# A change to a kernel

A Trainium2 kernel in Tile for eight cores. Each change is traced through the code before it is run; then its result is given, and at the end why.

## The inputs

From the reference program:

~~~python
kernel_name = 'mk_perceiver_d1_seqx_r4_5b818a'
~~~

The reference program's inputs, by name, type and shape, before any split over the cores:

~~~text
x: bfloat16 [2, 256, 256]
ctx_1024: bfloat16 [2, 4096, 256]
L0_xattn_w_q: bfloat16 [256, 1024]
L0_xattn_w_k: bfloat16 [256, 1024]
L0_xattn_w_v: bfloat16 [256, 1024]
L0_xattn_w_o: bfloat16 [1024, 256]
L0_attn_wq: bfloat16 [256, 256]
L0_attn_wk: bfloat16 [256, 256]
L0_attn_wv: bfloat16 [256, 256]
L0_attn_wo: bfloat16 [256, 256]
L0_ffn_Wg: bfloat16 [256, 8]
L0_ffn_bg: bfloat16 [8]
L0_ffn_W1: bfloat16 [8, 256, 256]
L0_ffn_b1: bfloat16 [8, 256]
L0_ffn_W2: bfloat16 [8, 256, 256]
L0_ffn_b2: bfloat16 [8, 256]
~~~

## The kernel

This version passes the check below.

~~~python
import numpy as np
import ml_dtypes
import concourse.bass as bass
import concourse.tile as tile
from concourse import mybir
BF = mybir.dt.bfloat16
F32 = mybir.dt.float32
AF = mybir.ActivationFunctionType
ALU = mybir.AluOpType
AX = mybir.AxisListType
ENG = mybir.EngineType
GROUPS = [list(range(8))]
EPS = 1e-5
BIG = 2.0**100
def input_shard_spec():
    return {}
def kernel(tc, ins, outs):
    nc = tc.nc
    x, ctx = ins["x"], ins["ctx_1024"]
    out = outs[0]
    with (
        tc.sbuf_pool(name="const", bufs=1) as cp,
        tc.sbuf_pool(name="big", bufs=1) as bp,
        tc.sbuf_pool(name="work", bufs=2) as wp,
        tc.sbuf_pool(name="probs", bufs=4) as prp,
    ):
        xs = cp.tile([128, 4, 256], BF, name="xs")
        xt = x[:, :, :].rearrange("b (t p) d -> p (b t) d", p=128)
        ctxT = bp.tile([128, 2, 8192], BF, name="ctxT")
        def load_ctx(c):
            nc.sync.dma_start_transpose(
                out=ctxT[:, :, c * 512 : (c + 1) * 512],
                in_=ctx[c // 8, (c % 8) * 512 : (c % 8 + 1) * 512, :],
            )
        pid = nc.scalar.partition_id()
        nc.sync.dma_start(out=xs[:, 0:2, :], in_=xt[:, 0:2, :])
        load_ctx(0)
        nc.sync.dma_start(out=xs[:, 2:4, :], in_=xt[:, 2:4, :])
        for c in range(1, 16):
            load_ctx(c)
        ident_d = nc.inline_tensor(np.eye(128, dtype=ml_dtypes.bfloat16))
        ident = cp.tile([128, 128], BF, name="ident")
        nc.gpsimd.dma_start(out=ident[:], in_=ident_d[:, :])
        wq = cp.tile([128, 2, 128], BF, name="wq")
        wk = cp.tile([128, 2, 128], BF, name="wk")
        wv = cp.tile([128, 2, 128], BF, name="wv")
        for w_t, w_d in ((wk, "L0_xattn_w_k"), (wq, "L0_xattn_w_q"), (wv, "L0_xattn_w_v")):
            nc.scalar.dma_start(
                out=w_t[:],
                in_=ins[w_d][:, bass.ds(pid * 128, 128)].rearrange("(t p) n -> p t n", p=128),
            )
        x_own = cp.tile([128, 256], BF, name="x_own")
        xv = x[:, :, :].rearrange("b (t q) d -> (b t) q d", q=128)
        for h in range(2):
            for s in range(4):
                nc.scalar.dma_start(
                    out=x_own[h * 64 + s * 16 : h * 64 + (s + 1) * 16, :], in_=xv[s, bass.ds(pid * 16, 16), :]
                )
        pw = cp.tile([128, 2], F32, name="pw")
        nc.vector.memset(pw[:], -0.5)
        eps_t = cp.tile([128, 1], F32, name="eps_t")
        nc.vector.memset(eps_t[:], EPS)
        va = bp.tile([128, 64, 2, 65], BF, name="va")
        nc.gpsimd.memset(va[:, :, :, 64:65], 1.0)
        half_np = np.zeros((128, 8), dtype=np.float32)
        half_np[:64, 0:5] = (1.0, 1.0, 0.0, 0.0, 1.0)
        half_np[64:, 0:5] = (-4.0, 4.0, 2.0, 2.0, 0.0)
        half_d = nc.inline_tensor(half_np)
        hc = cp.tile([128, 8], F32, name="hc")
        nc.gpsimd.dma_start(out=hc[:], in_=half_d[:, :])
        ramp_d = nc.inline_tensor(np.tile(np.arange(8, dtype=np.float32), (64, 1)))
        ramp = cp.tile([64, 8], F32, name="ramp")
        nc.gpsimd.dma_start(out=ramp[:], in_=ramp_d[:, :])
        wg = cp.tile([128, 2, 8], BF, name="wg")
        nc.gpsimd.dma_start(out=wg[:], in_=ins["L0_ffn_Wg"][:, :].rearrange("(t p) e -> p t e", p=128))
        bg = cp.tile([1, 8], BF, name="bg")
        nc.gpsimd.dma_start(out=bg[:], in_=ins["L0_ffn_bg"][:].rearrange("(o e) -> o e", o=1))
        ones1 = cp.tile([1, 64], BF, name="ones1")
        nc.gpsimd.memset(ones1[:], 1.0)
        wn = bp.tile([128, 3, 2, 256], BF, name="wn")
        wo1 = bp.tile([128, 8, 256], BF, name="wo1")
        w1 = bp.tile([128, 16, 256], BF, name="w1")
        w2 = bp.tile([128, 16, 256], BF, name="w2")
        maskb = bp.tile([16, 8, 256], BF, name="maskb")
        b2x = bp.tile([16, 256], BF, name="b2x")
        mask_np = np.zeros((16, 8, 256), dtype=ml_dtypes.bfloat16)
        for e in range(8):
            mask_np[e, e, :] = BIG
        mask_d = nc.inline_tensor(mask_np)
        def after(c, dst):
            nc.gpsimd.tensor_copy(dst, ctxT[: dst.shape[0], 0, c * 512 : c * 512 + 1])
        after(5, wn[:, 0, 0, 0:1])
        for i, n in enumerate(("L0_attn_wq", "L0_attn_wk", "L0_attn_wv")):
            nc.gpsimd.dma_start(out=wn[:, i], in_=ins[n][:, :].rearrange("(t p) d -> p t d", p=128))
        after(14, wo1[:, 0, 0:1])
        nc.gpsimd.dma_start(out=wo1[:], in_=ins["L0_xattn_w_o"][:, :].rearrange("(r p) n -> p r n", p=128))
        after(15, w1[:, 0, 0:1])
        nc.gpsimd.dma_start(out=w1[:], in_=ins["L0_ffn_W1"][:, :, :].rearrange("e (t p) i -> p (e t) i", p=128))
        after(15, w2[:, 0, 0:1])
        nc.gpsimd.dma_start(out=w2[:], in_=ins["L0_ffn_W2"][:, :, :].rearrange("e (t p) i -> p (e t) i", p=128))
        after(15, maskb[:, 0, 0:1])
        nc.gpsimd.dma_start(out=maskb[0:8], in_=mask_d[0:8])
        for e in range(8):
            nc.gpsimd.dma_start(out=maskb[8:16, e, :], in_=ins["L0_ffn_b1"][:, :])
        nc.gpsimd.dma_start(out=b2x[0:8], in_=mask_d[8:16, 0, :])
        nc.gpsimd.dma_start(out=b2x[8:16], in_=ins["L0_ffn_b2"][:, :])
        oT = cp.tile([128, 8, 4, 16], BF, name="oT")
        wqkvT = bp.tile([128, 2, 768], BF, name="wqkvT")
        woT = bp.tile([128, 2, 256], BF, name="woT")
        xc = cp.tile([64, 256], F32, name="xc")
        with tc.psum_pool(name="acc", bufs=1) as accp, tc.psum_pool(name="ps", bufs=3) as pp:
            qT = cp.tile([128, 512], BF, name="qT")
            kT = bp.tile([128, 8192], BF, name="kT")
            xnT = cp.tile([128, 4, 2, 128], BF, name="xnT")
            def queries(b):
                st = wp.tile([128, 2, 6], F32, name="st")
                mv = wp.tile([128, 2, 2], F32, name="mv")
                rs = wp.tile([128, 2], F32, name="rs")
                xn = wp.tile([128, 2, 256], BF, name="xn")
                for t in range(2):
                    nc.vector.bn_stats(st[:, t, :], xs[:, 2 * b + t, :])
                for t in range(2):
                    nc.vector.bn_aggr(mv[:, t, :], st[:, t, :])
                nc.gpsimd.tensor_scalar(rs[:].rearrange("p (t o) -> p t o", o=1), mv[:, :, 1:2], EPS, None, ALU.add)
                nc.gpsimd.tensor_tensor(rs[:], rs[:], pw[:], ALU.pow)
                tp = pp.tile([128, 4, 128], BF, name="tp", tag="sc")
                for t in range(2):
                    nc.vector.tensor_scalar(
                        xn[:, t, :], xs[:, 2 * b + t, :], mv[:, t, 0:1], rs[:, t : t + 1], ALU.subtract, ALU.mult
                    )
                    for d in range(2):
                        nc.tensor.transpose(tp[:, 2 * t + d, :], xn[:, t, d * 128 : (d + 1) * 128], ident[:])
                nc.vector.tensor_copy(xnT[:, 2 * b : 2 * b + 2, :, :], tp[:].rearrange("p (t d) n -> p t d n", t=2))
                qp = pp.tile([128, 256], F32, name="qp", tag="sc")
                for d in range(2):
                    nc.tensor.matmul(qp[:], wq[:, d, :], xnT[:, 2 * b : 2 * b + 2, d, :], start=d == 0, stop=d == 1)
                nc.vector.tensor_copy(qT[:, b * 256 : (b + 1) * 256], qp[:])
            def proj(c):
                kv = pp.tile([128, 2, 512], F32, name="kv", tag="sc")
                sl = slice(c * 512, (c + 1) * 512)
                for d in range(2):
                    nc.tensor.matmul(kv[:, 0, :], wk[:, d, :], ctxT[:, d, sl], start=d == 0, stop=d == 1)
                for t in range(4):
                    for d in range(2):
                        nc.tensor.matmul(
                            kv[:, 1, t * 128 : (t + 1) * 128],
                            ctxT[:, d, c * 512 + t * 128 : c * 512 + (t + 1) * 128],
                            wv[:, d, :],
                            start=d == 0,
                            stop=d == 1,
                        )
                nc.vector.tensor_copy(kT[:, sl], kv[:, 0, :])
                nc.vector.tensor_copy(
                    va[:, c * 4 : (c + 1) * 4, :, 0:64],
                    kv[:, 1, :].rearrange("p (t h e) -> p t h e", t=4, h=2),
                )
            def scores(i):
                b = i // 16
                sc = pp.tile([128, 2, 2, 256], F32, name="sc", tag="sc")
                for t in range(2):
                    k0 = (2 * i + t) * 128
                    for h in range(2):
                        nc.tensor.matmul(
                            sc[:, h, t, :],
                            kT[64 * h : 64 * h + 64, k0 : k0 + 128],
                            qT[64 * h : 64 * h + 64, b * 256 : (b + 1) * 256],
                            start=True,
                            stop=True,
                        )
                pr = prp.tile([128, 2, 2, 256], BF, name="pr")
                nc.scalar.activation(pr[:], sc[:], AF.Exp, scale=0.125)
                return pr
            o_ps = [accp.tile([128, 2, 2, 65], F32, name=f"o_ps{b}") for b in range(2)]
            def attend(i, pr):
                b = i // 16
                for t in range(2):
                    kt = 2 * i + t
                    for qt in range(2):
                        for h in range(2):
                            nc.tensor.matmul(
                                o_ps[b][:, qt, h, :],
                                pr[:, h, t, qt * 128 : (qt + 1) * 128],
                                va[:, kt, h, :],
                                start=(kt % 32 == 0 and qt == 0 and h == 0),
                                stop=kt % 32 == 31,
                                skip_group_check=True,
                            )
            def finish(b):
                rl = wp.tile([128, 2, 2, 1], F32, name="rl")
                on = wp.tile([128, 2, 2, 64], BF, name="on")
                nc.vector.reciprocal(rl[:], o_ps[b][:, :, :, 64:65])
                nc.vector.tensor_tensor(on[:], o_ps[b][:, :, :, 0:64], rl[:].to_broadcast([128, 2, 2, 64]), ALU.mult)
                ot = pp.tile([128, 2, 128], BF, name="ot", tag="sc")
                for t in range(2):
                    nc.tensor.transpose(ot[:, t, :], on[:, t, :, :], ident[:])
                nc.vector.tensor_copy(
                    oT[:, :, 2 * b : 2 * b + 2, :].rearrange("p s t q -> p t s q"),
                    ot[:].rearrange("p t (s q) -> p t s q", s=8),
                )
            wc = bp.tile([128, 3, 2, 256], BF, name="wc")
            scratch = nc.dram_tensor("wc_rows", [768, 256], BF)
            def centre(i):
                for t in range(2):
                    st = wp.tile([128, 6], F32, name="wst")
                    mv = wp.tile([128, 2], F32, name="wmv")
                    nc.vector.bn_stats(st[:], wn[:, i, t, :])
                    nc.vector.bn_aggr(mv[:], st[:])
                    nc.vector.tensor_scalar(wc[:, i, t, :], wn[:, i, t, :], mv[:, 0:1], None, ALU.subtract)
                nc.sync.dma_start(
                    out=scratch[i * 256 : (i + 1) * 256, :].rearrange("(t p) d -> p t d", p=128), in_=wc[:, i]
                )
                nc.sync.dma_start_transpose(
                    out=wqkvT[:, :, i * 256 : (i + 1) * 256], in_=scratch[i * 256 : (i + 1) * 256, :]
                )
            with tc.manual_schedule(engines={ENG.PE, ENG.Activation, ENG.DVE}):
                proj(0)
                queries(0)
                prev = []
                for c in range(16):
                    if c + 1 < 16:
                        proj(c + 1)
                    cur = [(2 * c, scores(2 * c)), (2 * c + 1, scores(2 * c + 1))]
                    for i, pr in prev:
                        attend(i, pr)
                    if c == 2:
                        queries(1)
                    if c in (5, 6, 7):
                        centre(c - 5)
                    if c == 10:
                        st = wp.tile([64, 6], F32, name="xst")
                        mv = wp.tile([64, 2], F32, name="xmv")
                        nc.vector.bn_stats(st[:], x_own[0:64, :])
                        nc.vector.bn_aggr(mv[:], st[:])
                        nc.vector.tensor_scalar(xc[:], x_own[0:64, :], mv[:, 0:1], None, ALU.subtract)
                    if c == 9:
                        finish(0)
                    prev = cur
                for i, pr in prev:
                    attend(i, pr)
                finish(1)
            nc.sync.dma_start_transpose(out=woT[:], in_=ins["L0_attn_wo"][:, :])
        g1 = cp.tile([128, 8, 64], BF, name="g1")
        with tc.collective(replica_groups=GROUPS, shared_outs=[g1[:]], sems=1) as cc:
            inc = cc.remote_dma_broadcast_einops(
                g1[:], oT[:].rearrange("p s t q -> p s (t q)"), remote_sem=cc.sems[0], rearrange="R p S f -> S p R f"
            )
            cc.wait_inc(cc.sems[0], inc, acquire=[g1[:]])
        with tc.psum_pool(name="unit", bufs=3) as up, tc.psum_pool(name="misc", bufs=2) as mp:
            def transpose_64(src, name, copy):
                ps = mp.tile([128, 2, 64], BF, name=name + "_ps", tag="m")
                for d in range(2):
                    nc.tensor.transpose(ps[:, d, :], src[:, d * 128 : (d + 1) * 128], ident[0:64, 0:64])
                t = wp.tile([128, 2, 64], BF, name=name)
                copy(t[:], ps[:])
                return t
            x1p = mp.tile([128, 256], F32, name="x1p", tag="m")
            for r in range(8):
                for h in range(2):
                    nc.tensor.matmul(
                        x1p[64 * h : 64 * h + 64, :], g1[:, r, :], wo1[:, r, :], start=r == 0, stop=r == 7, skip_group_check=True
                    )
            x1c = cp.tile([64, 256], BF, name="x1c")
            nc.vector.tensor_tensor(x1c[:], x1p[0:64, :], xc[:], ALU.add)
            x1 = cp.tile([128, 256], F32, name="x1")
            nc.vector.tensor_tensor(x1[:], x1p[:], x_own[:], ALU.add)
            x1T = transpose_64(x1c, "x1T", nc.scalar.copy)
            st1 = wp.tile([128, 6], F32, name="st1")
            mv1 = wp.tile([128, 2], F32, name="mv1")
            rstd = wp.tile([128, 1], F32, name="rstd")
            nc.vector.bn_stats(st1[:], x1[:])
            nc.vector.bn_aggr(mv1[:], st1[:])
            nc.scalar.activation(rstd[:], mv1[:, 1:2], AF.Sqrt, bias=eps_t[:])
            nc.vector.reciprocal(rstd[:], rstd[:])
            rs0 = wp.tile([128, 1], F32, name="rs0")
            nc.vector.tensor_tensor(rs0[:], rstd[:], hc[:, 0:1], ALU.mult)
            qk = mp.tile([128, 256], F32, name="qk", tag="m")
            for d in range(2):
                for h in range(2):
                    nc.tensor.matmul(
                        qk[64 * h : 64 * h + 64, :],
                        x1T[:, d, :],
                        wqkvT[:, d, h * 256 : (h + 1) * 256],
                        start=d == 0,
                        stop=d == 1,
                        skip_group_check=True,
                    )
            vp = mp.tile([64, 256], F32, name="vp", tag="m")
            for d in range(2):
                nc.tensor.matmul(vp[:], x1T[:, d, :], wqkvT[:, d, 512:768], start=d == 0, stop=d == 1)
            sq = wp.tile([128, 256], F32, name="sq")
            nc.scalar.activation(sq[:], qk[:], AF.Square, scale=rstd[:])
            vn = cp.tile([64, 8, 2, 17], BF, name="vn")
            nc.gpsimd.memset(vn[:, :, :, 16:17], 1.0)
            nc.scalar.mul(vn[:, :, :, 0:16], vp[:].rearrange("p (s j e) -> p s j e", s=8, j=2), rstd[0:64, :])
            nrm = wp.tile([128, 16], F32, name="nrm")
            nc.vector.tensor_reduce(nrm[:], sq[:].rearrange("p (h e) -> p h e", e=16), AX.X, ALU.add)
            beta = wp.tile([128, 16], F32, name="beta")
            coef = wp.tile([128, 16], F32, name="coef")
            nc.vector.tensor_scalar(beta[:], nrm[:], -1.0, None, ALU.add)
            nc.vector.reciprocal(beta[:], beta[:])
            nc.vector.tensor_scalar(coef[:], beta[:], rs0[:], None, ALU.mult)
            aug = cp.tile([128, 4, 8, 16], BF, name="aug")
            nc.gpsimd.memset(aug[:], 0.0)
            bview = beta[:].rearrange("p (s j o) -> p j s o", j=2, o=1)
            for j in range(2):
                nc.vector.tensor_tensor(
                    aug[:, 2 * j, :, :],
                    qk[:].rearrange("p (s j e) -> p j s e", s=8, j=2)[:, j],
                    coef[:].rearrange("p (s j o) -> p j s o", j=2, o=1)[:, j].to_broadcast([128, 8, 16]),
                    ALU.mult,
                )
            nc.gpsimd.tensor_scalar(aug[:, 1::2, :, 0:1], bview, hc[:, 1:2], hc[:, 2:3], ALU.mult, ALU.add)
            nc.gpsimd.tensor_scalar(aug[:, 1::2, :, 1:2], bview, hc[:, 3:4], hc[:, 4:5], ALU.mult, ALU.add)
            at = mp.tile([128, 4, 128], BF, name="at", tag="m")
            for g in range(4):
                nc.tensor.transpose(at[:, g, :], aug[:, g, :, :], ident[:])
            augT = cp.tile([128, 4, 128], BF, name="augT")
            nc.vector.tensor_copy(augT[:], at[:])
            d2 = cp.tile([64, 8, 128], BF, name="d2")
            v2 = cp.tile([128, 4, 34], BF, name="v2")
            with tc.collective(replica_groups=GROUPS, shared_outs=[d2[:], v2[:]], sems=2) as cc:
                inc0 = cc.remote_dma_broadcast_einops(
                    v2[:],
                    vn[:].rearrange("p s j e -> p s (j e)"),
                    remote_sem=cc.sems[0],
                    rearrange="R (s p) S e -> S (R p) s e",
                    sizes={"p": 16},
                )
                inc1 = cc.remote_dma_broadcast_einops(
                    d2[:], augT[:], remote_sem=cc.sems[1], rearrange="R (S p) g e -> S (g p) R e", sizes={"p": 16}
                )
                cc.wait_inc(cc.sems[0], inc0, acquire=[v2[:]])
                cc.wait_inc(cc.sems[1], inc1, acquire=[d2[:]])
            d2v = d2[:].rearrange("p r (c b t q) -> p c b t r q", c=2, b=2, t=2)
            k2 = cp.tile([64, 2, 2, 8, 16], BF, name="k2")
            for b in range(2):
                nc.vector.tensor_copy(k2[:, b], d2v[:, 1, b])
            o2 = mp.tile([128, 4, 2, 17], F32, name="o2", tag="m")
            wgt = {}
            for b in range(2):
                for j in range(2):
                    u = up.tile([128, 2, 256], F32, name="u", tag="u")
                    for t in range(2):
                        nc.tensor.matmul(
                            u[:, t, :],
                            k2[32 * j : 32 * j + 32, b, t, :, :],
                            d2v[32 * j : 32 * j + 32, 0, b],
                            start=True,
                            stop=True,
                        )
                    uf = u[:].rearrange("p t q -> p (t q)")
                    r = bp.tile([128, 512], F32, name=f"r{b}{j}")
                    ss = bp.tile([128, 512], F32, name=f"ss{b}{j}")
                    w = bp.tile([128, 2, 2, 128], BF, name=f"w{b}{j}")
                    if 2 * b + j < 3:
                        nc.scalar.activation(r[:], uf, AF.Relu)
                    else:
                        nc.vector.tensor_scalar(r[:], uf, 0.0, None, ALU.max)
                    nc.vector.scalar_tensor_tensor(ss[:], r[:], 2.0, r[:], ALU.add, ALU.mult)
                    nc.scalar.activation(ss[:], ss[:], AF.Sqrt)
                    nc.vector.scalar_tensor_tensor(
                        w[:].rearrange("p t a q -> p (t a q)"), r[:], 1.0, ss[:], ALU.add, ALU.subtract
                    )
                    wgt[b, j] = w
            for b in range(2):
                for j in range(2):
                    for tq in range(2):
                        for tk in range(2):
                            nc.tensor.matmul(
                                o2[:, 2 * b + tq, j, :],
                                wgt[b, j][:, tk, tq, :],
                                v2[:, 2 * b + tk, j * 17 : (j + 1) * 17],
                                start=tk == 0,
                                stop=tk == 1,
                            )
            r2 = wp.tile([128, 4, 2, 1], F32, name="r2")
            on2 = cp.tile([128, 4, 32], BF, name="on2")
            nc.vector.reciprocal(r2[:], o2[:, :, :, 16:17])
            nc.vector.tensor_tensor(
                on2[:].rearrange("p s (j e) -> p s j e", j=2),
                o2[:, :, :, 0:16],
                r2[:].to_broadcast([128, 4, 2, 16]),
                ALU.mult,
            )
            d3 = cp.tile([64, 8, 32], BF, name="d3")
            with tc.collective(replica_groups=GROUPS, shared_outs=[d3[:]], sems=1) as cc:
                inc = cc.remote_dma_broadcast_einops(
                    d3[:], on2[:], remote_sem=cc.sems[0], rearrange="R (S p) s e -> S (s p) R e", sizes={"p": 16}
                )
                cc.wait_inc(cc.sems[0], inc, acquire=[d3[:]])
            d3T = transpose_64(d3[:].rearrange("p r e -> p (r e)"), "d3T", nc.vector.tensor_copy)
            x2p = mp.tile([128, 256], F32, name="x2p", tag="m")
            for d in range(2):
                for h in range(2):
                    nc.tensor.matmul(
                        x2p[64 * h : 64 * h + 64, :], d3T[:, d, :], woT[:, d, :], start=d == 0, stop=d == 1, skip_group_check=True
                    )
            x2 = cp.tile([128, 256], F32, name="x2")
            nc.vector.tensor_tensor(x2[:], x2p[:], x1[:], ALU.add)
            st2 = wp.tile([64, 6], F32, name="st2")
            mv2 = wp.tile([64, 2], F32, name="mv2")
            sd2 = wp.tile([64, 1], F32, name="sd2")
            xn2 = wp.tile([64, 256], BF, name="xn2")
            nc.vector.bn_stats(st2[:], x2[0:64, :])
            nc.vector.bn_aggr(mv2[:], st2[:])
            nc.scalar.activation(sd2[:], mv2[:, 1:2], AF.Sqrt, bias=eps_t[0:64, :])
            nc.vector.reciprocal(sd2[:], sd2[:])
            nc.vector.tensor_scalar(xn2[:], x2[0:64, :], mv2[:, 0:1], sd2[:], ALU.subtract, ALU.mult)
            xn2T = transpose_64(xn2, "xn2T", nc.vector.tensor_copy)
            with tc.manual_schedule(engines={ENG.PE}):
                lg = mp.tile([64, 8], F32, name="lg", tag="m")
                for d in range(2):
                    nc.tensor.matmul(lg[:], xn2T[:, d, :], wg[:, d, :], start=d == 0, stop=False)
                nc.tensor.matmul(lg[:], ones1[:], bg[:], start=False, stop=True)
                lgs = wp.tile([64, 8], F32, name="lgs")
                nc.vector.tensor_copy(lgs[:], lg[:])
                m8 = wp.tile([64, 8], F32, name="m8")
                i8 = wp.tile([64, 8], mybir.dt.uint32, name="i8")
                nc.vector.max(m8[:], lgs[:])
                nc.vector.max_index(i8[:], m8[:], lgs[:])
                idx = wp.tile([64, 1], F32, name="idx")
                nc.vector.tensor_copy(idx[:], i8[:, 0:1])
                oh = wp.tile([64, 2, 8], BF, name="oh")
                nc.vector.tensor_scalar(oh[:, 1, :], ramp[:], idx[:], None, ALU.is_equal)
                nc.vector.tensor_scalar(oh[:, 0, :], ramp[:], idx[:], -1.0, ALU.not_equal, ALU.mult)
                hps = [up.tile([128, 8, 64], F32, name=f"hp{q}", tag="u") for q in range(2)]
                for e in range(8):
                    for it in range(2):
                        k = 2 * e + it
                        for d in range(2):
                            nc.tensor.matmul(
                                hps[k // 8][:, k % 8, :],
                                w1[:, 2 * e + d, it * 128 : (it + 1) * 128],
                                xn2T[:, d, :],
                                start=k % 8 == 0 and d == 0,
                                stop=False,
                                skip_group_check=True,
                            )
                ohp = mp.tile([16, 64], BF, name="ohp", tag="m")
                nc.tensor.transpose(ohp[:], oh[:].rearrange("p a e -> p (a e)"), ident[0:64, 0:64])
                ohT = wp.tile([16, 64], BF, name="ohT")
                nc.vector.tensor_copy(ohT[:], ohp[:])
                hT = [cp.tile([128, 8, 64], BF, name=f"hT{q}") for q in range(2)]
                for k in range(16):
                    nc.tensor.matmul(
                        hps[k // 8][:, k % 8, :],
                        maskb[:, k // 2, (k % 2) * 128 : (k % 2 + 1) * 128],
                        ohT[:],
                        start=False,
                        stop=True,
                        skip_group_check=True,
                    )
                    if k % 8 == 7:
                        nc.scalar.activation(hT[k // 8][:], hps[k // 8][:], AF.Gelu)
                x2h = cp.tile([128, 128], F32, name="x2h")
                nc.gpsimd.tensor_copy(x2h[0:64, :], x2[0:64, 0:128])
                nc.gpsimd.tensor_copy(x2h[64:128, :], x2[64:128, 128:256])
                y = mp.tile([128, 128], F32, name="y", tag="m")
                for h in range(2):
                    nc.tensor.matmul(
                        y[64 * h : 64 * h + 64, :], ohT[:], b2x[:, h * 128 : (h + 1) * 128], start=True, stop=False, skip_group_check=True
                    )
                for k in range(16):
                    for h in range(2):
                        nc.tensor.matmul(
                            y[64 * h : 64 * h + 64, :],
                            hT[k // 8][:, k % 8, :],
                            w2[:, k, h * 128 : (h + 1) * 128],
                            start=False,
                            stop=k == 15,
                            skip_group_check=True,
                        )
            yo = cp.tile([128, 128], BF, name="yo")
            nc.vector.tensor_tensor(yo[:], y[:], x2h[:], ALU.add)
            fin = cp.tile([128, 8, 128], BF, name="fin")
            with tc.collective(replica_groups=GROUPS, shared_outs=[fin[:]], sems=1) as cc:
                inc = cc.remote_dma_broadcast_einops(
                    fin[:], yo[:], remote_sem=cc.sems[0], repeat="R (t p) f -> S (R p) t f", sizes={"p": 16}
                )
                cc.wait_inc(cc.sems[0], inc, acquire=[fin[:]])
            for h in range(2):
                (nc.sync, nc.scalar)[h].dma_start(
                    out=out[:, :, h * 128 : (h + 1) * 128].rearrange("b (t p) d -> p (b t) d", p=128),
                    in_=fin[:, 4 * h : 4 * h + 4, :],
                )
~~~

## The check

Each version is built for the chip and then run in the instruction-level simulator with its race detector on. The run must end, and the outputs must be finite and agree with the reference within bounds. A version can fail by a data race, a semaphore race, a deadlock, NaN or inf, wrong values, a read of memory that it has not written, or a refusal by the build. The simulator fills memory that was never written with NaN and refuses most reads of bytes that still belong to an earlier tile. Tile gives a tile its slot at its first write; tiles of one tag take their slots in the order in which the code first writes them, while other ready work may be reordered; a deadlock over slots is found when the kernel is built.

## Change 1, to the kernel above

~~~diff
--- before.py
+++ after.py
@@ -56,27 +56,12 @@
                 nc.scalar.dma_start(
                     out=x_own[h * 64 + s * 16 : h * 64 + (s + 1) * 16, :], in_=xv[s, bass.ds(pid * 16, 16), :]
                 )
-        pw = cp.tile([128, 2], F32, name="pw")
+        pw = cp.tile([128, 4], F32, name="pw")
         nc.vector.memset(pw[:], -0.5)
         eps_t = cp.tile([128, 1], F32, name="eps_t")
         nc.vector.memset(eps_t[:], EPS)
         va = bp.tile([128, 64, 2, 65], BF, name="va")
         nc.gpsimd.memset(va[:, :, :, 64:65], 1.0)
-        half_np = np.zeros((128, 8), dtype=np.float32)
-        half_np[:64, 0:5] = (1.0, 1.0, 0.0, 0.0, 1.0)
-        half_np[64:, 0:5] = (-4.0, 4.0, 2.0, 2.0, 0.0)
-        half_d = nc.inline_tensor(half_np)
-        hc = cp.tile([128, 8], F32, name="hc")
-        nc.gpsimd.dma_start(out=hc[:], in_=half_d[:, :])
-        ramp_d = nc.inline_tensor(np.tile(np.arange(8, dtype=np.float32), (64, 1)))
-        ramp = cp.tile([64, 8], F32, name="ramp")
-        nc.gpsimd.dma_start(out=ramp[:], in_=ramp_d[:, :])
-        wg = cp.tile([128, 2, 8], BF, name="wg")
-        nc.gpsimd.dma_start(out=wg[:], in_=ins["L0_ffn_Wg"][:, :].rearrange("(t p) e -> p t e", p=128))
-        bg = cp.tile([1, 8], BF, name="bg")
-        nc.gpsimd.dma_start(out=bg[:], in_=ins["L0_ffn_bg"][:].rearrange("(o e) -> o e", o=1))
-        ones1 = cp.tile([1, 64], BF, name="ones1")
-        nc.gpsimd.memset(ones1[:], 1.0)
         wn = bp.tile([128, 3, 2, 256], BF, name="wn")
         wo1 = bp.tile([128, 8, 256], BF, name="wo1")
         w1 = bp.tile([128, 16, 256], BF, name="w1")
@@ -89,70 +74,61 @@
         mask_d = nc.inline_tensor(mask_np)
         def after(c, dst):
             nc.gpsimd.tensor_copy(dst, ctxT[: dst.shape[0], 0, c * 512 : c * 512 + 1])
-        after(5, wn[:, 0, 0, 0:1])
-        for i, n in enumerate(("L0_attn_wq", "L0_attn_wk", "L0_attn_wv")):
-            nc.gpsimd.dma_start(out=wn[:, i], in_=ins[n][:, :].rearrange("(t p) d -> p t d", p=128))
-        after(14, wo1[:, 0, 0:1])
-        nc.gpsimd.dma_start(out=wo1[:], in_=ins["L0_xattn_w_o"][:, :].rearrange("(r p) n -> p r n", p=128))
-        after(15, w1[:, 0, 0:1])
-        nc.gpsimd.dma_start(out=w1[:], in_=ins["L0_ffn_W1"][:, :, :].rearrange("e (t p) i -> p (e t) i", p=128))
-        after(15, w2[:, 0, 0:1])
-        nc.gpsimd.dma_start(out=w2[:], in_=ins["L0_ffn_W2"][:, :, :].rearrange("e (t p) i -> p (e t) i", p=128))
-        after(15, maskb[:, 0, 0:1])
-        nc.gpsimd.dma_start(out=maskb[0:8], in_=mask_d[0:8])
-        for e in range(8):
-            nc.gpsimd.dma_start(out=maskb[8:16, e, :], in_=ins["L0_ffn_b1"][:, :])
-        nc.gpsimd.dma_start(out=b2x[0:8], in_=mask_d[8:16, 0, :])
-        nc.gpsimd.dma_start(out=b2x[8:16], in_=ins["L0_ffn_b2"][:, :])
         oT = cp.tile([128, 8, 4, 16], BF, name="oT")
         wqkvT = bp.tile([128, 2, 768], BF, name="wqkvT")
         woT = bp.tile([128, 2, 256], BF, name="woT")
         xc = cp.tile([64, 256], F32, name="xc")
-        with tc.psum_pool(name="acc", bufs=1) as accp, tc.psum_pool(name="ps", bufs=3) as pp:
+        with (
+            tc.psum_pool(name="acc", bufs=1) as accp,
+            tc.psum_pool(name="ps", bufs=2) as pp,
+        ):
             qT = cp.tile([128, 512], BF, name="qT")
             kT = bp.tile([128, 8192], BF, name="kT")
             xnT = cp.tile([128, 4, 2, 128], BF, name="xnT")
-            def queries(b):
+            xn = cp.tile([128, 4, 256], BF, name="xn")
+            def normalise(b):
                 st = wp.tile([128, 2, 6], F32, name="st")
                 mv = wp.tile([128, 2, 2], F32, name="mv")
                 rs = wp.tile([128, 2], F32, name="rs")
-                xn = wp.tile([128, 2, 256], BF, name="xn")
                 for t in range(2):
                     nc.vector.bn_stats(st[:, t, :], xs[:, 2 * b + t, :])
                 for t in range(2):
                     nc.vector.bn_aggr(mv[:, t, :], st[:, t, :])
                 nc.gpsimd.tensor_scalar(rs[:].rearrange("p (t o) -> p t o", o=1), mv[:, :, 1:2], EPS, None, ALU.add)
-                nc.gpsimd.tensor_tensor(rs[:], rs[:], pw[:], ALU.pow)
-                tp = pp.tile([128, 4, 128], BF, name="tp", tag="sc")
+                nc.gpsimd.tensor_tensor(rs[:], rs[:], pw[:, 0:2], ALU.pow)
                 for t in range(2):
                     nc.vector.tensor_scalar(
-                        xn[:, t, :], xs[:, 2 * b + t, :], mv[:, t, 0:1], rs[:, t : t + 1], ALU.subtract, ALU.mult
-                    )
+                        xn[:, 2 * b + t, :], xs[:, 2 * b + t, :], mv[:, t, 0:1], rs[:, t : t + 1], ALU.subtract, ALU.mult
+                    )
+            def queries(b):
+                tp = accp.tile([128, 4, 128], BF, name="tp", tag="misc")
+                for t in range(2):
                     for d in range(2):
-                        nc.tensor.transpose(tp[:, 2 * t + d, :], xn[:, t, d * 128 : (d + 1) * 128], ident[:])
+                        nc.tensor.transpose(tp[:, 2 * t + d, :], xn[:, 2 * b + t, d * 128 : (d + 1) * 128], ident[:])
                 nc.vector.tensor_copy(xnT[:, 2 * b : 2 * b + 2, :, :], tp[:].rearrange("p (t d) n -> p t d n", t=2))
-                qp = pp.tile([128, 256], F32, name="qp", tag="sc")
+                qp = accp.tile([128, 256], F32, name="qp", tag="misc")
                 for d in range(2):
                     nc.tensor.matmul(qp[:], wq[:, d, :], xnT[:, 2 * b : 2 * b + 2, d, :], start=d == 0, stop=d == 1)
                 nc.vector.tensor_copy(qT[:, b * 256 : (b + 1) * 256], qp[:])
-            def proj(c):
-                kv = pp.tile([128, 2, 512], F32, name="kv", tag="sc")
+            def proj_k(c, copy):
+                kp = accp.tile([128, 512], F32, name="kp", tag="kp")
                 sl = slice(c * 512, (c + 1) * 512)
                 for d in range(2):
-                    nc.tensor.matmul(kv[:, 0, :], wk[:, d, :], ctxT[:, d, sl], start=d == 0, stop=d == 1)
+                    nc.tensor.matmul(kp[:], wk[:, d, :], ctxT[:, d, sl], start=d == 0, stop=d == 1)
+                copy(kT[:, sl], kp[:])
+            def proj_v(c):
+                vp = accp.tile([128, 4, 128], F32, name="vp", tag="vp")
                 for t in range(4):
                     for d in range(2):
                         nc.tensor.matmul(
-                            kv[:, 1, t * 128 : (t + 1) * 128],
+                            vp[:, t, :],
                             ctxT[:, d, c * 512 + t * 128 : c * 512 + (t + 1) * 128],
                             wv[:, d, :],
                             start=d == 0,
                             stop=d == 1,
                         )
-                nc.vector.tensor_copy(kT[:, sl], kv[:, 0, :])
                 nc.vector.tensor_copy(
-                    va[:, c * 4 : (c + 1) * 4, :, 0:64],
-                    kv[:, 1, :].rearrange("p (t h e) -> p t h e", t=4, h=2),
+                    va[:, c * 4 : (c + 1) * 4, :, 0:64], vp[:].rearrange("p t (h e) -> p t h e", h=2)
                 )
             def scores(i):
                 b = i // 16
@@ -170,29 +146,32 @@
                 pr = prp.tile([128, 2, 2, 256], BF, name="pr")
                 nc.scalar.activation(pr[:], sc[:], AF.Exp, scale=0.125)
                 return pr
-            o_ps = [accp.tile([128, 2, 2, 65], F32, name=f"o_ps{b}") for b in range(2)]
+            acc = {}
             def attend(i, pr):
                 b = i // 16
+                if i % 16 == 0:
+                    acc[b] = accp.tile([128, 2, 2, 65], F32, name="o_ps", tag="acc")
                 for t in range(2):
                     kt = 2 * i + t
                     for qt in range(2):
                         for h in range(2):
                             nc.tensor.matmul(
-                                o_ps[b][:, qt, h, :],
+                                acc[b][:, qt, h, :],
                                 pr[:, h, t, qt * 128 : (qt + 1) * 128],
                                 va[:, kt, h, :],
                                 start=(kt % 32 == 0 and qt == 0 and h == 0),
                                 stop=kt % 32 == 31,
                                 skip_group_check=True,
                             )
-            def finish(b):
+            on = [cp.tile([128, 2, 2, 64], BF, name=f"on{b}") for b in range(2)]
+            def divide(b):
                 rl = wp.tile([128, 2, 2, 1], F32, name="rl")
-                on = wp.tile([128, 2, 2, 64], BF, name="on")
-                nc.vector.reciprocal(rl[:], o_ps[b][:, :, :, 64:65])
-                nc.vector.tensor_tensor(on[:], o_ps[b][:, :, :, 0:64], rl[:].to_broadcast([128, 2, 2, 64]), ALU.mult)
-                ot = pp.tile([128, 2, 128], BF, name="ot", tag="sc")
-                for t in range(2):
-                    nc.tensor.transpose(ot[:, t, :], on[:, t, :, :], ident[:])
+                nc.vector.reciprocal(rl[:], acc[b][:, :, :, 64:65])
+                nc.vector.tensor_tensor(on[b][:], acc[b][:, :, :, 0:64], rl[:].to_broadcast([128, 2, 2, 64]), ALU.mult)
+            def turn(b):
+                ot = accp.tile([128, 2, 128], BF, name="ot", tag="misc")
+                for t in range(2):
+                    nc.tensor.transpose(ot[:, t, :], on[b][:, t, :, :], ident[:])
                 nc.vector.tensor_copy(
                     oT[:, :, 2 * b : 2 * b + 2, :].rearrange("p s t q -> p t s q"),
                     ot[:].rearrange("p t (s q) -> p t s q", s=8),
@@ -212,32 +191,72 @@
                 nc.sync.dma_start_transpose(
                     out=wqkvT[:, :, i * 256 : (i + 1) * 256], in_=scratch[i * 256 : (i + 1) * 256, :]
                 )
-            with tc.manual_schedule(engines={ENG.PE, ENG.Activation, ENG.DVE}):
-                proj(0)
+            with tc.manual_schedule(engines={ENG.PE, ENG.Activation, ENG.DVE, ENG.Pool}):
+                tiny = cp.tile([128, 1], F32, name="tiny")
+                nc.scalar.activation(tiny[:], eps_t[:], AF.Exp)
+                normalise(0)
+                proj_k(0, nc.scalar.copy)
                 queries(0)
+                proj_v(0)
+                normalise(1)
+                half_np = np.zeros((128, 8), dtype=np.float32)
+                half_np[:64, 0:5] = (1.0, 1.0, 0.0, 0.0, 1.0)
+                half_np[64:, 0:5] = (-4.0, 4.0, 2.0, 2.0, 0.0)
+                half_d = nc.inline_tensor(half_np)
+                hc = cp.tile([128, 8], F32, name="hc")
+                nc.gpsimd.dma_start(out=hc[:], in_=half_d[:, :])
+                ramp_d = nc.inline_tensor(np.tile(np.arange(8, dtype=np.float32), (64, 1)))
+                ramp = cp.tile([64, 8], F32, name="ramp")
+                nc.gpsimd.dma_start(out=ramp[:], in_=ramp_d[:, :])
+                wg = cp.tile([128, 2, 8], BF, name="wg")
+                nc.gpsimd.dma_start(out=wg[:], in_=ins["L0_ffn_Wg"][:, :].rearrange("(t p) e -> p t e", p=128))
+                bg = cp.tile([1, 8], BF, name="bg")
+                nc.gpsimd.dma_start(out=bg[:], in_=ins["L0_ffn_bg"][:].rearrange("(o e) -> o e", o=1))
+                ones1 = cp.tile([1, 64], BF, name="ones1")
+                nc.gpsimd.memset(ones1[:], 1.0)
+                after(5, wn[:, 0, 0, 0:1])
+                for i, n in enumerate(("L0_attn_wq", "L0_attn_wk", "L0_attn_wv")):
+                    nc.gpsimd.dma_start(out=wn[:, i], in_=ins[n][:, :].rearrange("(t p) d -> p t d", p=128))
+                after(14, wo1[:, 0, 0:1])
+                nc.gpsimd.dma_start(out=wo1[:], in_=ins["L0_xattn_w_o"][:, :].rearrange("(r p) n -> p r n", p=128))
+                after(15, w1[:, 0, 0:1])
+                nc.gpsimd.dma_start(out=w1[:], in_=ins["L0_ffn_W1"][:, :, :].rearrange("e (t p) i -> p (e t) i", p=128))
+                after(15, w2[:, 0, 0:1])
+                nc.gpsimd.dma_start(out=w2[:], in_=ins["L0_ffn_W2"][:, :, :].rearrange("e (t p) i -> p (e t) i", p=128))
+                after(15, maskb[:, 0, 0:1])
+                nc.gpsimd.dma_start(out=maskb[0:8], in_=mask_d[0:8])
+                for e in range(8):
+                    nc.gpsimd.dma_start(out=maskb[8:16, e, :], in_=ins["L0_ffn_b1"][:, :])
+                nc.gpsimd.dma_start(out=b2x[0:8], in_=mask_d[8:16, 0, :])
+                nc.gpsimd.dma_start(out=b2x[8:16], in_=ins["L0_ffn_b2"][:, :])
                 prev = []
                 for c in range(16):
                     if c + 1 < 16:
-                        proj(c + 1)
+                        proj_k(c + 1, nc.scalar.copy if c == 0 else nc.vector.tensor_copy)
+                        proj_v(c + 1)
                     cur = [(2 * c, scores(2 * c)), (2 * c + 1, scores(2 * c + 1))]
                     for i, pr in prev:
                         attend(i, pr)
                     if c == 2:
                         queries(1)
-                    if c in (5, 6, 7):
-                        centre(c - 5)
-                    if c == 10:
+                    if c in (10, 11, 12):
+                        centre(c - 10)
+                    if c == 13:
                         st = wp.tile([64, 6], F32, name="xst")
                         mv = wp.tile([64, 2], F32, name="xmv")
                         nc.vector.bn_stats(st[:], x_own[0:64, :])
                         nc.vector.bn_aggr(mv[:], st[:])
                         nc.vector.tensor_scalar(xc[:], x_own[0:64, :], mv[:, 0:1], None, ALU.subtract)
+                    if c == 8:
+                        divide(0)
                     if c == 9:
-                        finish(0)
+                        turn(0)
                     prev = cur
+                nc.scalar.activation(tiny[:], eps_t[:], AF.Sqrt)
                 for i, pr in prev:
                     attend(i, pr)
-                finish(1)
+                divide(1)
+                turn(1)
             nc.sync.dma_start_transpose(out=woT[:], in_=ins["L0_attn_wo"][:, :])
         g1 = cp.tile([128, 8, 64], BF, name="g1")
         with tc.collective(replica_groups=GROUPS, shared_outs=[g1[:]], sems=1) as cc:
@@ -245,7 +264,7 @@
                 g1[:], oT[:].rearrange("p s t q -> p s (t q)"), remote_sem=cc.sems[0], rearrange="R p S f -> S p R f"
             )
             cc.wait_inc(cc.sems[0], inc, acquire=[g1[:]])
-        with tc.psum_pool(name="unit", bufs=3) as up, tc.psum_pool(name="misc", bufs=2) as mp:
+        with tc.psum_pool(name="unit", bufs=4) as up, tc.psum_pool(name="misc", bufs=4) as mp:
             def transpose_64(src, name, copy):
                 ps = mp.tile([128, 2, 64], BF, name=name + "_ps", tag="m")
                 for d in range(2):
@@ -332,43 +351,52 @@
                 cc.wait_inc(cc.sems[0], inc0, acquire=[v2[:]])
                 cc.wait_inc(cc.sems[1], inc1, acquire=[d2[:]])
             d2v = d2[:].rearrange("p r (c b t q) -> p c b t r q", c=2, b=2, t=2)
-            k2 = cp.tile([64, 2, 2, 8, 16], BF, name="k2")
-            for b in range(2):
-                nc.vector.tensor_copy(k2[:, b], d2v[:, 1, b])
+            k2 = [cp.tile([64, 2, 8, 16], BF, name=f"k2_{b}") for b in range(2)]
+            nc.vector.tensor_copy(k2[0][:], d2v[:, 1, 0])
+            nc.gpsimd.tensor_copy(k2[1][:], d2v[:, 1, 1])
             o2 = mp.tile([128, 4, 2, 17], F32, name="o2", tag="m")
-            wgt = {}
-            for b in range(2):
-                for j in range(2):
-                    u = up.tile([128, 2, 256], F32, name="u", tag="u")
-                    for t in range(2):
-                        nc.tensor.matmul(
-                            u[:, t, :],
-                            k2[32 * j : 32 * j + 32, b, t, :, :],
-                            d2v[32 * j : 32 * j + 32, 0, b],
-                            start=True,
-                            stop=True,
-                        )
-                    uf = u[:].rearrange("p t q -> p (t q)")
-                    r = bp.tile([128, 512], F32, name=f"r{b}{j}")
-                    ss = bp.tile([128, 512], F32, name=f"ss{b}{j}")
-                    w = bp.tile([128, 2, 2, 128], BF, name=f"w{b}{j}")
-                    if 2 * b + j < 3:
-                        nc.scalar.activation(r[:], uf, AF.Relu)
-                    else:
-                        nc.vector.tensor_scalar(r[:], uf, 0.0, None, ALU.max)
-                    nc.vector.scalar_tensor_tensor(ss[:], r[:], 2.0, r[:], ALU.add, ALU.mult)
-                    nc.scalar.activation(ss[:], ss[:], AF.Sqrt)
-                    nc.vector.scalar_tensor_tensor(
-                        w[:].rearrange("p t a q -> p (t a q)"), r[:], 1.0, ss[:], ALU.add, ALU.subtract
-                    )
-                    wgt[b, j] = w
+            us, rr, ss, wgt = [], [], [], []
+            for n in range(4):
+                b, j = n // 2, n % 2
+                u = up.tile([128, 2, 256], F32, name="u", tag="u")
+                for t in range(2):
+                    nc.tensor.matmul(
+                        u[:, t, :],
+                        k2[b][32 * j : 32 * j + 32, t, :, :],
+                        d2v[32 * j : 32 * j + 32, 0, b],
+                        start=True,
+                        stop=True,
+                    )
+                us.append(u[:].rearrange("p t q -> p (t q)"))
+                rr.append(bp.tile([128, 512], F32, name=f"r{n}"))
+                ss.append(bp.tile([128, 512], F32, name=f"ss{n}"))
+                wgt.append(bp.tile([128, 2, 2, 128], BF, name=f"w{n}"))
+            def clamp_a(n):
+                nc.scalar.activation(rr[n][:], us[n], AF.Relu)
+            def clamp_v(n):
+                nc.vector.tensor_scalar(rr[n][:], us[n], 0.0, None, ALU.max)
+            def square(n):
+                nc.vector.scalar_tensor_tensor(ss[n][:], rr[n][:], 2.0, rr[n][:], ALU.add, ALU.mult)
+            def root(n):
+                nc.scalar.activation(ss[n][:], ss[n][:], AF.Sqrt)
+            def weight(n):
+                nc.vector.scalar_tensor_tensor(
+                    wgt[n][:].rearrange("p t a q -> p (t a q)"), rr[n][:], 1.0, ss[n][:], ALU.add, ALU.subtract
+                )
+            with tc.manual_schedule(engines={ENG.Activation, ENG.DVE}):
+                for f, n in (
+                    (clamp_v, 0), (clamp_a, 1), (clamp_a, 2), (square, 0), (clamp_a, 3), (square, 1), (root, 0),
+                    (square, 2), (root, 1), (square, 3), (root, 2), (root, 3),
+                    (weight, 0), (weight, 1), (weight, 2), (weight, 3),
+                ):
+                    f(n)
             for b in range(2):
                 for j in range(2):
                     for tq in range(2):
                         for tk in range(2):
                             nc.tensor.matmul(
                                 o2[:, 2 * b + tq, j, :],
-                                wgt[b, j][:, tk, tq, :],
+                                wgt[2 * b + j][:, tk, tq, :],
                                 v2[:, 2 * b + tk, j * 17 : (j + 1) * 17],
                                 start=tk == 0,
                                 stop=tk == 1,
@@ -412,12 +440,10 @@
                 for d in range(2):
                     nc.tensor.matmul(lg[:], xn2T[:, d, :], wg[:, d, :], start=d == 0, stop=False)
                 nc.tensor.matmul(lg[:], ones1[:], bg[:], start=False, stop=True)
-                lgs = wp.tile([64, 8], F32, name="lgs")
-                nc.vector.tensor_copy(lgs[:], lg[:])
                 m8 = wp.tile([64, 8], F32, name="m8")
                 i8 = wp.tile([64, 8], mybir.dt.uint32, name="i8")
-                nc.vector.max(m8[:], lgs[:])
-                nc.vector.max_index(i8[:], m8[:], lgs[:])
+                nc.vector.max(m8[:], lg[:])
+                nc.vector.max_index(i8[:], m8[:], lg[:])
                 idx = wp.tile([64, 1], F32, name="idx")
                 nc.vector.tensor_copy(idx[:], i8[:, 0:1])
                 oh = wp.tile([64, 2, 8], BF, name="oh")
@@ -427,6 +453,11 @@
                 for e in range(8):
                     for it in range(2):
                         k = 2 * e + it
+                        if k == 12:
+                            ohp = mp.tile([16, 64], BF, name="ohp", tag="m")
+                            nc.tensor.transpose(ohp[:], oh[:].rearrange("p a e -> p (a e)"), ident[0:64, 0:64])
+                            ohT = wp.tile([16, 64], BF, name="ohT")
+                            nc.vector.tensor_copy(ohT[:], ohp[:])
                         for d in range(2):
                             nc.tensor.matmul(
                                 hps[k // 8][:, k % 8, :],
@@ -436,10 +467,6 @@
                                 stop=False,
                                 skip_group_check=True,
                             )
-                ohp = mp.tile([16, 64], BF, name="ohp", tag="m")
-                nc.tensor.transpose(ohp[:], oh[:].rearrange("p a e -> p (a e)"), ident[0:64, 0:64])
-                ohT = wp.tile([16, 64], BF, name="ohT")
-                nc.vector.tensor_copy(ohT[:], ohp[:])
                 hT = [cp.tile([128, 8, 64], BF, name=f"hT{q}") for q in range(2)]
                 for k in range(16):
                     nc.tensor.matmul(
@@ -472,14 +499,16 @@
                         )
             yo = cp.tile([128, 128], BF, name="yo")
             nc.vector.tensor_tensor(yo[:], y[:], x2h[:], ALU.add)
-            fin = cp.tile([128, 8, 128], BF, name="fin")
+            fin = cp.tile([128, 4, 256], BF, name="fin")
             with tc.collective(replica_groups=GROUPS, shared_outs=[fin[:]], sems=1) as cc:
-                inc = cc.remote_dma_broadcast_einops(
-                    fin[:], yo[:], remote_sem=cc.sems[0], repeat="R (t p) f -> S (R p) t f", sizes={"p": 16}
-                )
+                inc = 0
+                for h in range(2):
+                    inc += cc.remote_dma_broadcast_einops(
+                        fin[:, :, h * 128 : (h + 1) * 128],
+                        yo[64 * h : 64 * h + 64, :],
+                        remote_sem=cc.sems[0],
+                        repeat="R (s p) f -> S (R p) s f",
+                        sizes={"p": 16},
+                    )
                 cc.wait_inc(cc.sems[0], inc, acquire=[fin[:]])
-            for h in range(2):
-                (nc.sync, nc.scalar)[h].dma_start(
-                    out=out[:, :, h * 128 : (h + 1) * 128].rearrange("b (t p) d -> p (b t) d", p=128),
-                    in_=fin[:, 4 * h : 4 * h + 4, :],
-                )
+            nc.sync.dma_start(out=out[:, :, :].rearrange("b (t p) d -> p (b t) d", p=128), in_=fin[:])
~~~

### Trace

**Step 1. The diff, in order.**
- `pw` widens to `[128, 4]`. The Pool loads of `hc`, `ramp`, `wg`, `bg`, `ones1` and the `after(...)` chain move into the manual block.
- PSUM: `ps` drops to 2 buffers. `accp` gets tags `misc`, `kp`, `vp`, `acc`.
- `queries` splits into `normalise` and `queries`; `xn` is one `cp` tile. `proj` splits into `proj_k` and `proj_v`.
- `finish` splits into `divide` and `turn`. `o_ps` shares one slot for both batches.
- The manual block adds `ENG.Pool`, dummy `tiny` activations, later `centre` and `xc`.
- `unit` and `misc` become 4 buffers each. `k2` becomes two tiles, the second copied on Pool. The weight chain has a fixed order.
- `lgs` goes; `max` and `max_index` read PSUM. The `ohp` transpose moves to `k == 12`.
- `fin` becomes `[128, 4, 256]`, filled by two broadcasts on one semaphore, with one output DMA.

**Step 2. PSUM space.** In the first phase `sc` is 2·2·256·4 = 4096 bytes, two banks, times 2 buffers: 4 banks. `kp` is 2048 bytes, `vp` 4·128·4 = 2048, `acc` 2·2·65·4 = 1040, and `misc` at most 1024; that is one bank each, 4 more. The total is 8 of 8. In the second phase `u` and `hp` are 2048 bytes, 4 slots, and tag `m` has 4 slots of one bank: 8 of 8. Both fit exactly.

**Step 3. `pw` and the moved names.** `rs` is `[128, 2]` and is matched by `pw[:, 0:2]`, fully set by the memset. Are `hc`, `ramp`, `wg`, `bg`, `ones1` written before use? All are written inside the block and first read after the first collective. The names are in the function's scope, and `cp` is still open. Each writer is printed.

**Step 4. `normalise` and `queries`.** `normalise(0)` writes `xn[:, 0:2]` and `normalise(1)` writes `xn[:, 2:4]`; `queries(b)` reads `xn[:, 2 * b + t, ...]`, the same indices. `queries(1)` runs at c = 2, and `qT[:, 256:512]` is first read by `scores(16)` at c = 8. `misc` has one slot: `tp` is transposed into, copied to `xnT`, then `qp` takes the slot. The `qp` matmul needs `xnT` anyway, so the slot wait adds no cycle.

**Step 5. Does the ordered start lock up?** PE: k(0), transposes, q(0), v(0), k(1), v(1), scores(0), scores(1). ACT: `tiny`, copy kT0, copy kT1, exp(0), exp(1). DVE: normalise(0), copies of `tp`, `qp`, `va`(0), normalise(1), copy `va`(1). Pool: rs(0), rs(1), then loads.
- k(1) needs `kp` freed by the ACT copy of kT0, which needs only k(0).
- DVE in normalise(1) waits for Pool's rs(1), which needs `mv` from earlier DVE work and stands before every `after`.
- v(1) waits for the `va`(0) copy, earlier on DVE than normalise(1).

Every edge points to an earlier trip or position, so no cycle appears here.

**Step 6. Middle trip, c = 8 and 9.** At c = 8: k(9), v(9), scores(16), scores(17), attend(14), attend(15), then `divide(0)`. The last key tile of batch 0 is kt = 31, from attend(15), so the sum is complete. At c = 9, attend(16) takes the new `acc[1]` tile as `i % 16 == 0`. Its first write waits for `divide(0)`'s two DVE reads of the one slot. DVE before `divide(0)` holds the copies of k(9) and v(9), which need PE work that precedes attend(16). `turn(0)` then reads `on[0]` and no longer the accumulator.

Do accumulate bits mix? The first matmul of each batch has `start`; the Trainium skill's PSUM page says that clears the bits of the whole bank over the written quadrants, so the other columns overwrite first and then add. Nothing else lives in that bank.

**Step 7. `sc` and `pr` slots.** scores(2c) takes the slot of scores(2c−2), freed by exp(2c−2). exp(2c) needs a `pr` slot from attend(2c−4), issued on PE in trip c−1, before scores(2c). At c = 15 no projection is issued; attend(28, 29) runs, and attend(30, 31), `divide(1)`, `turn(1)` follow. There is no backward wait.

**Step 8. Pool in the block.** After rs(1) Pool waits for ctx chunks 5, 14, 15. These are SP DMAs issued before the block and depend on nothing from it. `wn` loads follow `after(5, ...)` and precede `after(14, ...)`, so `centre` at c = 10 has a source that Pool issues without waiting on DVE's later work. `xc` at c = 13 reads `x_own`, loaded up front.

The two `tiny` activations read `eps_t`, set by a memset, and nobody reads `tiny`.

**Step 9. `k2` and the unit chain.** `d2v[:, 1, b]` is `[64, 2, 8, 16]`, the shape of each `k2[b]`. Pool copies SBUF to SBUF, so PSUM is not touched. Four `u` tiles fill four slots, all live.
- ACT: clamp 1, 2, 3, root 0, 1, 2, 3.
- DVE: clamp 0, square 0, 1, 2, 3, weight 0 to 3.

square(1) needs clamp 1; root(0) needs square(0); weight(0) needs root(0). Nothing loops back. `ss[n]` is squared, rooted in place, then read, and `wgt[2 * b + j]` matches `n = 2b + j`. The `hp` tiles reuse slots after the clamps.

Do different row tiles share a bank? j = 0 and j = 1 write different `u` tiles, so no.

**Step 10. Router from PSUM.** `max` has one PSUM input. `max_index` takes `m8` from SBUF and `lg` from PSUM: one PSUM tensor, which the PSUM page allows. Values are identical fp32, so the index match is unaffected.

At `k == 12` PE waits for `oh`. That needs `lg`, issued earlier on PE, and DVE work that does not need `hps`. The transpose writes `ohp`, in a different bank from `hps`, so it leaves the `hps` bits alone. `hps[1]` started at k = 8 and continues with `start` false for other columns.

**Step 11. The last exchange.** Row 16s + p of half h of `yo` goes to `fin[16R + p, s, h * 128 + f]`. The output maps `fin[p, b·2 + t, d]` to token t·128 + p, where p = 16R + p'. Core R owns tokens 16R to 16R+15 of each tile s (`xv[s, bass.ds(pid * 16, 16), :]`), so the layout agrees. Both halves fill all 256 columns.

Can the wait pass early? It waits for the sum of both increments, so no proper subset satisfies it, whichever broadcast lands first. The return value's type is not printed; it is passed on as a count to `wait_inc`, so adding to 0 is consistent. Slices of `shared_outs` as destinations are likewise not shown elsewhere.

**Step 12. Weighing.** No fault is found. SBUF growth is trivial. The riskiest new access is attend(16)'s write to the slot shared with batch 0; `if c == 8: divide(0)`, placed before attend(16) in order, closes it. The residual doubt is the summed increment on sliced outputs. The forecast is a pass.

Verdict before the run: it passes the check (chance of passing: 83 in 100).

### Result

The version deadlocked.

~~~text
concourse.bass_interp.DeadlockException: Deadlock detected!
Tile w1_1126 (needed by I-1154, InstTensorScalarPtr from kernel.py::383) is waiting for a slot of tag 'w1' (without tag= or offset=, a tile's tag is its name) of pool 'big' (bufs=1); all of that tag's slots are held by w1_154.
If the tiles on a line above must be live at the same time, raise bufs= for their tag or give some of them another tag.
Core 0, ins I-1155, InstTensorScalarPtr from kernel.py::383 deadlocked waiting for instruction I-1154, InstTensorScalarPtr from kernel.py::383 to start in instruction I-1155
Core 0, ins I-1156, InstTensorScalarPtr from kernel.py::383 deadlocked waiting for instruction I-1155, InstTensorScalarPtr from kernel.py::383 to start in instruction I-1156
Core 0, ins I-1162, InstMatmult from kernel.py::397 deadlocked waiting for instruction I-1154, InstTensorScalarPtr from kernel.py::383 to complete in instruction I-1162
Core 0, ins I-1163, InstMatmult from kernel.py::397 deadlocked waiting for instruction I-1154, InstTensorScalarPtr from kernel.py::383 to complete in instruction I-1163
Core 0, ins I-1163, InstMatmult from kernel.py::397 deadlocked waiting for instruction I-1162, InstMatmult from kernel.py::397 to start in instruction I-1163
Core 0, ins I-1164, InstMatmult from kernel.py::397 deadlocked waiting for instruction I-1163, InstMatmult from kernel.py::397 to start in instruction I-1164
Core 0, ins I-1165, InstMatmult from kernel.py::397 
~~~

## Trying a fix

The message says tile w1_1126 waits for the one slot of tag 'w1' in pool 'big', held by w1_154. In `bp`, `w1` is the FFN weight tile, and the change's `name=f"w{n}"` makes w1 again at n = 1. I-1154 is `weight(1)`, its first write. The slot is freed only after the `hps` matmuls, which need `xn2T`, hence `o2`, hence I-1162, which waits for I-1154. I-1155 and I-1156 only queue behind it. n = 2 repeats the slip with `w2`, read by the `y` matmuls. The former `w{b}{j}` gave w00 to w11. The message is cut after I-1165. Renaming at this one `append` mends both clashes and leaves the loads alone. Names r0 to r3 and ss0 to ss3 clash with nothing in `bp`.

~~~diff
--- before.py
+++ after.py
@@ -371,5 +371,5 @@
                 rr.append(bp.tile([128, 512], F32, name=f"r{n}"))
                 ss.append(bp.tile([128, 512], F32, name=f"ss{n}"))
-                wgt.append(bp.tile([128, 2, 2, 128], BF, name=f"w{n}"))
+                wgt.append(bp.tile([128, 2, 2, 128], BF, name=f"wgt{n}"))
             def clamp_a(n):
                 nc.scalar.activation(rr[n][:], us[n], AF.Relu)
~~~

The names wgt0 to wgt3 occur nowhere else in `bp`, so `weight(1)` and `weight(2)` find free slots and `w1` and `w2` keep theirs. Two slots of 1024 bytes a partition are added; `bp` comes to 121600 bytes, which fits beside the small pools. The deadlock may have hidden a fault in later lines: the router reading `lg` in PSUM, or the two `fin` broadcasts with a summed count. Both traced as sound, so a pass is likely. Chance of passing: 88 in 100.

The patched version passed the check.

The pass confirms that separate tags remove the wait, and that nothing else in the change fails this check; the patched version was not run on a chip. The patch cures the fault. It adds no order and keeps the change's whole schedule, for 2048 more bytes per partition in `bp`. Giving the two FFN tiles other names, or each unit tile a `tag=` of its own, would mend it as well. The `w2` clash never showed in a run of its own.

## Why change 1 failed

The rule that decides the case is the slot rule: in a pool with `bufs=1`, two tiles of one tag cannot be live together unless `bufs=` is raised for their tag, and without `tag=` or `offset=` the tag is the name. The error message itself states how the tag is formed. The pool does not care that one tile holds loaded weights and the other a computed result. Before the change, the two-index names kept the unit tiles apart from every other tile of the pool, so each of them had a slot to itself.

On a chip. The build stops while the instructions are being ordered, so no program exists and nothing reaches a chip.

The trace in hindsight. Step 9 went wrong. It checked that "`wgt[2 * b + j]` matches `n = 2b + j`" and concluded "Nothing loops back", having looked for waits only in the engine order, the data needs and the `u` slots. It never expanded the f-string of the new names, though pool `bp` already printed `name="w1"` and `name="w2"`. Step 1 omitted the renaming of these tiles, and step 3 checked only the moved names. Step 12's "SBUF growth is trivial" could not show a shared slot, and its residual doubt, the summed increment, is in the patched version too, which passes. Its forecast of a pass was false: the write that it ranked riskiest, by attend(16), was not the one that blocked. Step 10 holds; the expert matmuls on `hps` that it followed are the late readers of `w1` that hold the slot.

To carry over. When a change adds or renames tiles without `tag=` or `offset=`, write out every name, f-strings expanded, and compare it with the other tiles of the same pool; with `bufs=1`, a match makes the newcomer wait for the older tile's last reader, which here depends on the newcomer.
